# A change to a kernel

A Trainium2 kernel in raw Bass. Each change is traced through the code before it is run; then its result is given, and at the end why.

## The inputs

From the reference program:

~~~python
kernel_name = 'mk_decoder_postln_d1_seqx_r8_0e14db'
~~~

The reference program's inputs, by name, type and shape:

~~~text
x: float32 [32, 56, 128]
ctx_1024: float32 [32, 1500, 128]
L0_attn_w_attn: float32 [128, 384]
L0_attn_b_attn: float32 [384]
L0_attn_w_proj: float32 [128, 128]
L0_attn_b_proj: float32 [128]
L0_xattn_wq: float32 [128, 128]
L0_xattn_wk: float32 [128, 128]
L0_xattn_wv: float32 [128, 128]
L0_xattn_wo: float32 [128, 128]
L0_xattn_rel_bias: float32 [32, 16]
L0_ffn_w1_w: float32 [512, 128]
L0_ffn_w1_s: float32 [512]
L0_ffn_w2_w: float32 [512, 128]
L0_ffn_w2_s: float32 [512]
L0_ffn_h1_w: float32 [512, 512]
L0_ffn_h1_s: float32 [512]
L0_ffn_h2_w: float32 [512, 512]
L0_ffn_h2_s: float32 [512]
L0_ffn_w3_w: float32 [128, 512]
L0_ffn_w3_s: float32 [128]
~~~

## The kernel

This version passes the check below. Parts that the changes do not touch are left out, as marked.

~~~python
from contextlib import ExitStack
import numpy as np
import concourse.bass as bass
from concourse import mybir
F32 = mybir.dt.float32
BF16 = mybir.dt.bfloat16
ALU = mybir.AluOpType
ACT = mybir.ActivationFunctionType
AX = mybir.AxisListType
B, T, C, S = 32, 56, 128, 1500
H, DH = 16, 8
HID = 512
P = 128
EPS = 1e-5
TOK = B * T
GB = 8
NG = B // GB
GT = GB * T
TT = 2 * T
NTG = GT // TT
PAIRS = H // 2
SLOTS = 6
KPART = (0, 1, 2, 0, 1, 0)
QPART = (0, 0, 0, 1, 1, 2)
STEP = SLOTS + 1
LANES = 2 * DH
M_ROW = STEP * LANES - 1
AUG = M_ROW + 3
HT = H * T
HALF = HT // 2
ST = -(-S // P)
CH = 500
NCH = S // CH
BOUND = (0, S - 2 * 512, S - 512, S)
FIRST_CH = BOUND[1]
RING = 3
SA_K = 2
SPARE = 2
Q_LOAD = 16 * SLOTS
BODY = 6
HEAD_START = 8
NEAR = 146
URANGE = NEAR + T - 1
VG = 6
A_COLS, B_COLS = 3 * T, 2 * T
PIECES = 5
E_RING = 4
ST_BANKS, MAX_BANKS = 3, 3
MASKED = -10000000000.0
LOWEST = -3.0e38
TWO_ONES = float(np.array([0x3F803F80], np.uint32).view(np.float32)[0])
def st_rows(j):
    return min(P, S - j * P)
class Shared:
    pass
def stack_rows(slot, first=0, lanes=LANES):
    return slice(STEP * first + slot, STEP * (first + lanes - 1) + slot + 1, STEP)
def stack_k(sp, d, m, u, signal, part=None):
    r = u % RING
    for slot, i in enumerate(KPART):
        if part is not None and i != part:
            continue
        sp.dma_start(m.kst[stack_rows(slot), r, :, :],
                     m.kparts[r, i, :, :].rearrange("(l p) s -> l p s", p=PAIRS)).then_inc(signal, 16)
def stack_q(sp, d, m, n, u, signal, slots=range(SLOTS)):
    for slot in slots:
        i = QPART[slot]
        sp.dma_start(m.qst[stack_rows(slot), u % RING, :, :].rearrange("l p c -> l (p c)"),
                     m.qparts[i, bass.ds(n, 1), :, :].rearrange("n l c -> (n l) c")).then_inc(signal, 16)
def store_q(sp, m, g):
    for i in range(3):
        for a in range(2):
            half = m.qparts[i, g * GB:(g + 1) * GB, DH * a:DH * (a + 1), :]
            sp.dma_start(half.rearrange("n l (p c) -> (l p) n c", c=TT)[:, :, a * T:(a + 1) * T],
                         m.qpart[a * C // 2:(a + 1) * C // 2, i, g * GT:(g + 1) * GT].rearrange(
                             "c (n t) -> c n t", t=T)).then_inc(m.s_qd[g], 16)
def max_scores(nc, m, dst, r, c, p):
    lo, hi = BOUND[c], BOUND[c + 1]
    return nc.tensor.matmul(dst[0:TT, 0:hi - lo], m.qst[0:M_ROW, r, p, :], m.kst[0:M_ROW, r, p, lo:hi],
                            start=True, stop=True)
def reduce_scores(nc, m, src, r, c, p):
    if c == 0:
        return nc.vector.tensor_tensor_reduce(
            out=m.near_out[:, p % MAX_BANKS, :], in0=src[0:TT, 0:FIRST_CH], in1=m.near_nat[:, p, :],
            scale=1.0, scalar=LOWEST, op0=ALU.add, op1=ALU.max, accum_out=m.cmax[:, r, 0, p:p + 1])
    return nc.vector.tensor_reduce(m.cmax[:, r, c, p:p + 1], src[0:TT, 0:BOUND[c + 1] - BOUND[c]], AX.X, ALU.max)
def self_attention_block(nc, d, m):
    with ExitStack() as ctx:
        sem = lambda n: ctx.enter_context(nc.semaphore("sa_" + n))
        sb = lambda n, sh, dt=F32: ctx.enter_context(nc.sbuf_tensor(n, sh, dt))
# ... lines 91 to 110 left out
        ps = ctx.enter_context(nc.psum_tensor("sa_ps", [P, 8, 512], F32))
# ... lines 112 to 122 left out
        K_AT, K_BANK = {1: 0, 5: 1}, (6, 2)
        NEAR_AT = {7: 0, 8: 1}
        def schedule(stages):
            number = {"pt": 2, "x1": 4, 6: 5}
            for tau in range(NG + 5):
                yield tau, "start"
                for st in stages:
                    if 0 <= tau - number.get(st, st) < NG:
                        yield tau - number.get(st, st), st
        NIN, NLD = 16 * 4, 16 * 5
# ... lines 133 to 145 left out
            def clear_q(g):
                zeros = m.qst[:, :, :, :].rearrange("k r p c -> k (r p c)").rearrange("k (i z) -> k i z", i=3)
                sp.dma_start(m.qparts[:, g * GB:(g + 1) * GB, :, :].rearrange("i n l c -> (n l) i c"),
                             zeros).then_inc(s_qz[g], 16)
# ... lines 150 to 157 left out
            def store_k(n):
                sp.wait_ge(s_kr, 3 * n + 3)
                for i in range(3):
                    sp.dma_start(m.kparts[n, i, :, :], kpart[:, i, :]).then_inc(s_kw, 16)
# ... lines 162 to 205 left out
        def _(pe):
            pe.wait_ge(s_ur, 32)
            nc.tensor.matmul(ps[0:H, 5, 0:URANGE], rel[:, :], onehot[:, :], start=True, stop=True).then_inc(s_u, 1)
            for g, st in schedule((5, 1, 3, 4, 0, 2, 6)):
                if st == "start" and g in K_AT:
                    n = K_AT[g]
                    pe.wait_ge(s_wk, 16)
# ... lines 213 to 215 left out
                    for c in range(NCH):
                        if n and c == 0:
                            pe.wait_ge(s_kf, 3 * n)
                        if c == 2:
# ... lines 220 to 224 left out
                if (g, st) == (1, "start"):
                    pe.wait_ge(s_ld, NLD)
                if st == "start" and g in NEAR_AT:
                    i = NEAR_AT[g]
                    pe.wait_ge(s_un, 32)
# ... lines 230 to 261 left out
                if st == 2:
                    pe.wait_ge(s_p, g + 1)
                    if g:
                        pe.wait_ge(s_pte, g)
                    else:
                        pe.wait_ge(s_ue, 1)
                    for b in range(GB):
                        mm = nc.tensor.transpose(ps[0:T, 5, b * T:(b + 1) * T], sc[:, g, b, :], m.ident[0:T, 0:T])
                    mm.then_inc(s_pt, 1)
                if st == 3:
                    pe.wait_ge(s_pte, g + 1)
                    pe.wait_ge(s_ve, g + 1)
                    if g:
                        pe.wait_ge(s_oe, g)
                    else:
                        pe.wait_ge(s_kf, 3)
                    for b in range(GB):
# ... lines 279 to 303 left out
        def _(act):
# ... lines 305 to 308 left out
            for g, st in schedule((5, 3, 1, "pt", 4, 0, 6)):
                if st == "start" and g in NEAR_AT:
                    i = NEAR_AT[g]
                    cols = slice(i * 4 * TT, (i + 1) * 4 * TT)
                    act.wait_ge(s_nt, i + 1)
                    nc.scalar.copy(m.near_t0[:, cols], ps[:, 2, 0:4 * TT]).then_inc(s_nte, 1)
                    nc.scalar.copy(m.near_t1[:, cols], ps[0:NEAR - P, 3, 0:4 * TT]).then_inc(s_nte, 1)
                if st == "start" and g in K_AT:
                    n = K_AT[g]
                    if n:
# ... lines 319 to 354 left out
            def link(ins):
                count[0] += 1
                ins.then_inc(s_ch, 1)
                dve.wait_ge(s_ch, count[0])
# ... lines 359 to 420 left out
def feed_forward(nc, d, m, ctx, ps, ca):
    KC = HID // P
    sem = lambda n: ctx.enter_context(nc.semaphore("ff_" + n))
    sb = lambda n, sh, dt=F32: ctx.enter_context(nc.sbuf_tensor(n, sh, dt))
# ... lines 425 to 430 left out
    LAST = RING * PAIRS * S // 2
# ... lines 432 to 445 left out
    NLD = 16 * 10
    f = Shared()
    BANKS = 6
# ... lines 449 to 452 left out
    Y_BANK, T_BANK = (0, 1, 2, 1), 0
    def bank(n):
        return 2 + (n + 1) % BANKS
    def free(pe, n):
        if bank(n) == 2 and n < BANKS:
            pe.wait_ge(s_ye, 3)
        if bank(n) == 6 and n < BANKS:
            pe.wait_ge(ca.s_xr, B)
        if bank(n) == 7 and n < BANKS:
            pe.wait_ge(ca.s_dr, B)
        if n >= BANKS:
            kind, g, o, w = items[n - BANKS]
            s = {("in", 0): s_g, ("in", 1): s_u, ("h1", 0): s_h1, ("h2", 0): s_h2}[kind, w]
            pe.wait_ge(s, g * KC + o + 1)
    def loads(sp):
        for dst, src in ((w1, "w1"), (w2, "w2")):
            sp.dma_start(dst, d[src]).then_inc(s_ld, 16)
        for i in range(4):
            sp.dma_start(scales[:, i, :], d["scales"][i]).then_inc(s_ld, 16)
        sp.dma_start(s3[:, :], d["s3"].broadcast_to([TT, C])).then_inc(s_ld, 16)
        for dst, src in ((h1, "h1"), (h2, "h2"), (w3, "w3")):
            sp.dma_start(dst, d[src].rearrange("(k p) n -> p k n", p=P)).then_inc(s_ld, 16)
    def stores(sp):
        for g in range(NG):
            sp.wait_ge(s_o, g + 1)
            sp.dma_start(d["out"][g * GT:(g + 1) * GT, :].rearrange("(i p) c -> p i c", p=TT),
                         res[:, g, :, :]).then_inc(s_out, 16)
        sp.wait_ge(s_out, 16 * NG)
    def constants(pool):
        nc.gpsimd.memset(eps[:, :], EPS).then_inc(s_eps, 1)
    def project(pe, g):
        if g == 0:
            pe.wait_ge(m.s_wo, 16)
            pe.wait_ge(m.s_mr, B * PAIRS * NCH)
        if g == 3:
            pe.wait_ge(s_ye, 2)
        pe.wait_ge(ca.s_xh, 2 * GB * (g + 1))
        for i in range(NTG):
            t0 = g * GT + i * TT
            for k in range(2):
                mm = nc.tensor.matmul(ps[0:TT, Y_BANK[g], i * C:(i + 1) * C], m.xh[:, k, t0:t0 + TT],
                                      m.wo[:, k, :], start=(k == 0), stop=(k == 1))
        mm.then_inc(s_y, 1)
    def tensor(pe):
        def transposes(g):
            pe.wait_ge(s_x2, g + 1)
            if g:
                pe.wait_ge(s_te, g)
            for i in range(NTG):
                mm = nc.tensor.transpose(ps[:, T_BANK, i * TT:(i + 1) * TT], x2[:, g, i, :], m.ident[0:TT, 0:TT])
            mm.then_inc(s_t, 1)
        def product(n):
            kind, g, o, w = items[n]
            free(pe, n)
            if kind == "in":
                pe.wait_ge(s_te, g + 1)
                mm = nc.tensor.matmul(ps[:, bank(n), 0:GT], (w1, w2)[w][:, o * P:(o + 1) * P], x2t[:, g, :],
                                      start=True, stop=True)
            else:
                weights, src, s = (h1, ha, s_u) if kind == "h1" else (h2, hb, s_h1)
                pe.wait_ge(s, (g + 1) * KC)
                for k in range(KC):
                    mm = nc.tensor.matmul(ps[:, bank(n), 0:GT], weights[:, k, o * P:(o + 1) * P], src[:, k, g, :],
                                          start=(k == 0), stop=(k == KC - 1))
            mm.then_inc(s_mm, 1)
        def output(g):
            pe.wait_ge(s_h2, (g + 1) * KC)
            if g >= 2:
                pe.wait_ge(s_y3e, g - 1)
            for i in range(NTG):
                for k in range(KC):
                    mm = nc.tensor.matmul(ps[0:TT, g % 2, i * C:(i + 1) * C], ha[:, k, g, i * TT:(i + 1) * TT],
                                          w3[:, k, :], start=(k == 0), stop=(k == KC - 1))
            mm.then_inc(s_y3, 1)
        transposes(0)
        pe.wait_ge(s_ld, NLD)
        for g in range(NG):
            for n in range(2 * KC * g, 2 * KC * (g + 1)):
                product(n)
                if n == 2 * KC * g + KC and g + 1 < NG:
                    transposes(g + 1)
            if g == 0:
                project(pe, 3)
        for n in range(2 * KC * NG, 3 * KC * NG):
            product(n)
        for g in range(NG):
            for n in range(KC * (3 * NG + g), KC * (3 * NG + g + 1)):
                product(n)
            if g:
                output(g - 1)
        output(NG - 1)
    def deviation(act, g, last=0):
        if (g, last) == (0, 0):
            act.wait_ge(s_eps, 1)
        act.wait_ge(s_var, last + g + 1)
        nc.scalar.activation(sd[:, g, :], mv[:, g, :, 1], ACT.Sqrt, bias=eps[:, 0:1]).then_inc(s_sd, 1)
    def scalar(act):
        def transposed(g):
            act.wait_ge(s_t, g + 1)
            nc.scalar.copy(x2t[:, g, :], ps[:, T_BANK, 0:GT]).then_inc(s_te, 1)
        transposed(0)
        act.wait_ge(s_ld, NLD)
        for g in range(NG):
            for o in range(KC):
                n = number["in", g, o, 0]
                act.wait_ge(s_mm, n + 1)
                if g * KC + o >= 2:
                    act.wait_ge(s_u, g * KC + o - 1)
                nc.scalar.activation(gate[:, o % 2, :], ps[:, bank(n), 0:GT], ACT.Silu,
                                     scale=scales[:, 0, o:o + 1]).then_inc(s_g, 1)
                if o == KC // 2 and g + 1 < NG:
                    transposed(g + 1)
            if g + 2 < NG:
                deviation(act, g + 2)
        for kind, row, dst, s in (("h1", 2, hb, s_h1), ("h2", 3, ha, s_h2)):
            for g in range(NG):
                for o in range(KC):
                    n = number[kind, g, o, 0]
                    act.wait_ge(s_mm, n + 1)
                    nc.scalar.activation(dst[:, o, g, :], ps[:, bank(n), 0:GT], ACT.Gelu,
                                         scale=scales[:, row, o:o + 1]).then_inc(s, 1)
                if kind == "h2" and g:
                    deviation(act, g - 1, NG)
        deviation(act, NG - 1, NG)
    count = [0]
    def link(dve, ins):
        count[0] += 1
        ins.then_inc(s_ch, 1)
        dve.wait_ge(s_ch, count[0])
    def residual(dve, g):
        dve.wait_ge(s_y, g + 1)
        nc.vector.tensor_tensor(res[:, g, :, :].rearrange("p i c -> p (i c)"), ps[0:TT, Y_BANK[g], :],
                                res[:, g, :, :].rearrange("p i c -> p (i c)"), ALU.add).then_inc(s_ye, 1)
        dve.wait_ge(s_ye, g + 1)
    def moments(dve, g):
        for i in range(NTG):
            ins = nc.vector.bn_stats(stats[:, g, i, :], res[:, g, i, :])
        link(dve, ins)
        for i in range(NTG):
            ins = nc.vector.bn_aggr(mv[:, g, i, :], stats[:, g, i, :])
        ins.then_inc(s_var, 1)
    def scaled(dve, g, dst, done, last=0):
        dve.wait_ge(s_sd, last + g + 1)
        link(dve, nc.vector.reciprocal(rstd[:, g, :], sd[:, g, :]))
        for i in range(NTG):
            ins = nc.vector.tensor_scalar(dst[:, g, i, :], res[:, g, i, :], mv[:, g, i, 0:1],
                                          rstd[:, g, i:i + 1], ALU.subtract, ALU.mult)
        ins.then_inc(done, 1)
    def vector(dve):
        dve.wait_ge(s_ld, NLD)
        for g in range(NG):
            for o in range(KC):
                n = number["in", g, o, 1]
                dve.wait_ge(s_mm, n + 1)
                dve.wait_ge(s_g, g * KC + o + 1)
                nc.vector.scalar_tensor_tensor(out=ha[:, o, g, :], in0=ps[:, bank(n), 0:GT],
                                               scalar=scales[:, 1, o:o + 1], in1=gate[:, o % 2, :],
                                               op0=ALU.mult, op1=ALU.mult).then_inc(s_u, 1)
            if g == 1:
                residual(dve, 3)
            if g + 2 < NG:
                moments(dve, g + 2)
                scaled(dve, g + 2, x2, s_x2)
        for g in range(NG):
            dve.wait_ge(s_y3, g + 1)
            nc.vector.tensor_tensor(y3[:, g % 2, :, :], ps[0:TT, g % 2, :].rearrange("p (i c) -> p i c", i=NTG),
                                    s3[:, :].unsqueeze(1).broadcast_to([TT, NTG, C]), ALU.mult).then_inc(s_y3e, 1)
            dve.wait_ge(s_y3e, g + 1)
            link(dve, nc.vector.tensor_tensor(res[:, g, :, :], y3[:, g % 2, :, :], x2[:, g, :, :], ALU.add))
            moments(dve, g)
            scaled(dve, g, res, s_o, NG)
    f.loads, f.stores, f.constants, f.project, f.tensor = loads, stores, constants, project, tensor
    f.deviation, f.scalar, f.residual, f.moments, f.vector = deviation, scalar, residual, moments, vector
    f.scaled = lambda dve, g: scaled(dve, g, x2, s_x2)
    return f
def cross_attention_and_feed_forward_block(nc, d, m):
    with ExitStack() as ctx:
        sem = lambda n: ctx.enter_context(nc.semaphore("ca_" + n))
        sb = lambda n, sh, dt=F32: ctx.enter_context(nc.sbuf_tensor(n, sh, dt))
        wk, wv, sel, ctxt = m.wk, m.wv, m.sel, m.ctxt
        k_left, kpart = sb("k_left", [C, S]), sb("kpart", [C, 3, S], BF16)
        e_sb = sb("e_sb", [P, E_RING, HT])
        nm3, nmp, ident_b = sb("nm3", [TT, 3, PAIRS], BF16), sb("nmp", [3 * PAIRS, TT], BF16), sb("ident_b", [TT, TT], BF16)
        x_sb, den, rec = sb("x_sb", [P, PIECES * T]), sb("den", [P, PIECES * T]), sb("rec", [P, PIECES * T])
        own, x_own = sb("own", [P, PIECES]), sb("x_own", [P, PIECES * T])
        ps = ctx.enter_context(nc.psum_tensor("ps", [P, 8, 512], F32))
        max_ps, st_ps, pv_ps, misc = ps[:, 0:3, :], ps[:, 3:6, :], ps[:, 6, :], ps[:, 7, :]
        nm_ps = pv_ps[:, 512 - 2 * PAIRS:512].rearrange("q (i p) -> q i p", i=2)
        s_own = sem("own")
        s_ctx = m.s_ctx
        s_kw, s_q = [sem(f"kw{i}") for i in range(3)], [sem(f"q{r}") for r in range(RING)]
        s_md = [sem(f"md{r}") for r in range(2)]
        s_mx, s_mr = m.s_mx, m.s_mr
        s_st, s_kp, s_vp, s_nt, s_pv, s_dn = (sem(n) for n in ("st", "kp", "vp", "nt", "pv", "dn"))
        s_kf, s_ve, s_ex, s_xr, s_nr, s_dr = (sem(n) for n in ("kf", "ve", "ex", "xr", "nr", "dr"))
        s_kr, s_k3, s_ro, s_n0, s_n1, s_n2, s_ib = (sem(n) for n in ("kr", "k3", "ro", "n0", "n1", "n2", "ib"))
        s_nb, s_nm, s_rc, s_xo, s_xh, s_kz = (sem(n) for n in ("nb", "nm", "rc", "xo", "xh", "kz"))
        ca = Shared()
        ca.s_xr, ca.s_dr, ca.s_xh, ca.kpart = s_xr, s_dr, s_xh, kpart
        f = feed_forward(nc, d, m, ctx, ps, ca)
        block = ctx.enter_context(nc.Block())
        def batch(g, u):
            return BODY * g + u
        def run(iteration):
            def whole(eng):
                for b in range(FIRST, B + 1):
                    iteration(0, b)
            return whole
        def filled(g, n, ring, step):
            return BODY // ring * step * g + step * (n // ring + 1)
        def later(g, n):
            return SA_K <= n < B
        def wait(eng, s, v):
            if not isinstance(v, int) or v > 0:
                eng.wait_ge(s, v)
        def live(g, n):
            return not isinstance(g, int) or 0 <= n < B
        FIRST = -2
        M0 = ST - HEAD_START // 2
        CHUNKS = PAIRS * NCH
        PROJECT = {(B - 1, 2): 0, (B - 1, 4): 1, (B, 1): 2}
        PAIRED = ST // 2
        NMT = M0 + 1
        MISC = {8: ("v", 0, 2), NMT: ("nmt", 0, 1), 10: ("v", 1, 2), 0: ("k", 0, 3), 1: ("v", 2, 1),
                3: ("k", 1, 3), 5: ("k", 2, 3), 7: ("den", 0, -1)}
        LATE, AT_ONCE = (1, 3, 5), (0, 2)
        NM, REC_A, REC_B, XH = M0 - 1, 8, 9, 11
        def max_items(g, u, j):
            for i in range(2):
                lag, n = (1, 2 * (j + ST - M0) + i) if j < M0 else (2, 2 * (j - M0) + i)
                if live(g, u + lag):
                    yield lag, n, n // PAIRS, n % PAIRS
        def max_order(g, u, j):
            items = list(max_items(g, u, j))
            if j == ST - 1:
                return items[:1]
            if j == 0:
                return [(lag - 1, n, c, p) for lag, n, c, p in list(max_items(g, u - 1, ST - 1))[1:]] + items
            return items
        def reduce_order(g, u, j):
            if j == 0:
                return max_order(g, u, 0)[:-1]
            return (max_order(g, u, 0)[-1:] if j == 1 else []) + max_order(g, u, j)
        def misc_user(g, u, j):
            user = MISC.get(j)
            if (u, j) == (FIRST + 1, 0):
                user = None
            if (u, j) == (FIRST + 1, 2):
                user = ("k", 0, 3)
            return user if user and (later if user[0] == "k" else live)(g, u + user[2]) else None
        def misc_free(pe, g, u, j):
            for back in range(1, 4 * ST):
                uu, jj = u + (j - back) // ST, (j - back) % ST
                user = misc_user(g, uu, jj)
                if user:
                    kind, part, lag = user
                    n = batch(g, uu + lag)
                    if kind == "k":
                        pe.wait_ge(s_kf, 3 * (n - SA_K) + part + 1)
                    elif kind == "v":
                        pe.wait_ge(s_ve, 3 * n + part + 1)
                    else:
                        pe.wait_ge(s_dr if kind == "den" else s_nr, n + 1)
                    return
        @block.tensor
        def _(pe):
            def scores(g, u, j):
                if j == 0:
                    pe.wait_ge(s_md[u % 2], filled(g, u, 2, 16))
                K = st_rows(j)
                for h in range(2):
                    w = 2 * (batch(g, u) * ST + j) + h
                    wait(pe, s_ex, w - ST_BANKS + 1)
                    for p in range(4):
                        mm = nc.tensor.matmul(st_ps[0:K, w % ST_BANKS, p * TT:(p + 1) * TT],
                                              m.kst[0:AUG, u % RING, 4 * h + p, j * P:j * P + K],
                                              m.qst[0:AUG, u % RING, 4 * h + p, :],
                                              start=True, stop=True)
                    mm.then_inc(s_st, 1)
            def max_chunk(g, u, item):
                lag, n, c, p = item
                r = (u + lag) % RING
                if n == 0:
                    if later(g, u + lag):
                        pe.wait_ge(s_q[r], filled(g, u + lag - SA_K, RING, Q_LOAD))
                    else:
                        pe.wait_ge(m.s_ql[r], Q_LOAD)
                    pe.wait_ge(m.s_kl[r], filled(g, u + lag, RING, 96))
                wait(pe, s_mr, batch(g, u + lag) * CHUNKS + n - MAX_BANKS + 1)
                max_scores(nc, m, max_ps[:, n % MAX_BANKS, :], r, c, p).then_inc(s_mx, 1)
            def value_pair(g, u, t):
                n = batch(g, u)
                wait(pe, s_ex, 2 * (n * ST + t + 2))
                if t == 0:
                    wait(pe, s_xr, n)
                    wait(pe, s_ve, 3 * n + 3)
                for j in (t, t + 1):
                    K = st_rows(j)
                    for q in range(4):
                        nc.tensor.matmul(pv_ps[32 * q:32 * q + 32, 0:A_COLS],
                                         m.vals[0:K, u % 2, j, 32 * q:32 * q + 32],
                                         e_sb[0:K, j % E_RING, q * A_COLS:(q + 1) * A_COLS],
                                         start=(j == 0), stop=(j == ST - 1), skip_group_check=True)
                for j in (t, t + 1):
                    K = st_rows(j)
                    for i in range(2):
                        q = i + 2 * (j % 2)
                        off = 4 * A_COLS + i * B_COLS
                        mm = nc.tensor.matmul(pv_ps[32 * q:32 * q + 32, A_COLS:A_COLS + B_COLS],
                                              m.vals[0:K, u % 2, j, 32 * (4 + i):32 * (5 + i)],
                                              e_sb[0:K, j % E_RING, off:off + B_COLS],
                                              start=False, stop=(j >= ST - 2), skip_group_check=True)
                mm.then_inc(s_pv, 1)
            def iteration(g, u):
                for j in range(ST):
                    if live(g, u):
                        scores(g, u, j)
                    chunks = max_order(g, u, j)
                    if chunks:
                        max_chunk(g, u, chunks[0])
                    if j == NMT and live(g, u + 1):
                        pe.wait_ge(s_nm, batch(g, u + 1) + 1)
                    pv = (g, u - 1, ST - 2) if j == 1 else (g, u, j - 3)
                    if j % 2 and live(g, pv[1]):
                        value_pair(*pv)
                    user = misc_user(g, u, j)
                    if user and user[0] == "nmt":
                        misc_free(pe, g, u, j)
                        pe.wait_ge(s_ib, 1)
                        nc.tensor.matmul(misc[0:3 * PAIRS, 0:TT], nm3[:, :, :].rearrange("q i p -> q (i p)"),
                                         ident_b[:, :], start=True, stop=True).then_inc(s_nt, 1)
                    for item in chunks[1:]:
                        max_chunk(g, u, item)
                    if (u, j) in PROJECT:
                        f.project(pe, PROJECT[u, j])
                    if not user or user[0] == "nmt":
                        continue
                    kind, part, lag = user
                    if u < 0:
                        pe.wait_ge(m.s_w, 16 * 3)
                    misc_free(pe, g, u, j)
                    n, r = batch(g, u + lag), (u + lag) % RING
                    if kind in ("k", "v") and part == 0:
                        pe.wait_ge(s_ctx[r], filled(g, u + lag, RING, 16))
                    if kind == "k":
                        nc.tensor.matmul(misc[:, 0:CH], wk[:, :], ctxt[:, r, part * CH:(part + 1) * CH],
                                         start=True, stop=True).then_inc(s_kp, 1)
                    if kind == "v":
                        for i in range(4):
                            t = 4 * part + i
                            mm = nc.tensor.matmul(misc[0:st_rows(t), i * C:(i + 1) * C],
                                                  ctxt[:, r, t * P:t * P + st_rows(t)], wv[:, :],
                                                  start=True, stop=True)
                        mm.then_inc(s_vp, 1)
                    if kind == "den":
                        pe.wait_ge(s_xr, n + 1)
                        nc.tensor.matmul(misc[:, 0:A_COLS], sel[:, 0, :], x_sb[:, 0:A_COLS], start=True, stop=True)
                        nc.tensor.matmul(misc[:, A_COLS:A_COLS + B_COLS], sel[:, 1, :],
                                         x_sb[:, A_COLS:A_COLS + B_COLS], start=True, stop=True).then_inc(s_dn, 1)
            run(iteration)(pe)
            f.tensor(pe)
        @block.vector
        def _(dve):
            def iteration(g, u):
                b = batch(g, u)
                for j in range(ST):
                    if j < 2 and live(g, u):
                        for h in range(2):
                            w = 2 * (b * ST + j) + h
                            dve.wait_ge(s_st, w + 1)
                            if j == 0:
                                t, near = st_ps[:, w % ST_BANKS, 0:HALF], m.near_t0[:, h * HALF:(h + 1) * HALF]
                            else:
                                t = st_ps[0:NEAR - P, w % ST_BANKS, 0:HALF].rearrange("p (h t) -> p h t", t=T)
                                t = t[:, :, T - NEAR + P:T]
                                near = m.near_t1[:, h * HALF:(h + 1) * HALF].rearrange("p (h t) -> p h t", t=T)
                                near = near[:, :, T - NEAR + P:T]
                            nc.vector.tensor_tensor(t, t, near, ALU.add).then_inc(s_nb, 1)
                    if (u, j) == (B - 1, 6):
                        for grp in range(2):
                            f.residual(dve, grp)
                            f.moments(dve, grp)
                    if (u, j) == (B, 0):
                        f.scaled(dve, 0)
                        f.scaled(dve, 1)
                        f.residual(dve, 2)
                    if j == XH and live(g, u - 1):
                        dve.wait_ge(s_ro, b)
                        dve.wait_ge(s_rc, 2 * b)
                        nc.vector.tensor_tensor(rec[:, :], x_own[:, :], rec[:, :], ALU.mult).then_inc(s_xo, 1)
                    for lag, n, c, p in reduce_order(g, u, j):
                        dve.wait_ge(s_mx, (b + lag) * CHUNKS + n + 1)
                        reduce_scores(nc, m, max_ps[:, n % MAX_BANKS, :], (u + lag) % 2, c, p).then_inc(s_mr, 1)
                    if j == NM and live(g, u + 1):
                        dve.wait_ge(s_mr, (b + 2) * CHUNKS)
                        wait(dve, s_nt, b + 1)
                        wait(dve, s_nm, b + 1)
                        nc.vector.tensor_reduce(nm_ps[0:TT, 0, :], m.cmax[:, (u + 1) % 2, :, :].rearrange("q c p -> q p c"),
                                                AX.X, ALU.max, negate=True).then_inc(s_n0, 1)
                        dve.wait_ge(s_n0, b + 2)
                        nc.vector.tensor_copy(nm3[:, 0, :], nm_ps[0:TT, 0, :]).then_inc(s_n1, 1)
                        dve.wait_ge(s_n1, 2 * b + 3)
                        nc.vector.tensor_tensor(nm_ps[0:TT, 1, :], nm_ps[0:TT, 0, :], nm3[:, 0, :], ALU.subtract).then_inc(s_n1, 1)
                        dve.wait_ge(s_n1, 2 * b + 4)
                        nc.vector.tensor_copy(nm3[:, 1, :], nm_ps[0:TT, 1, :]).then_inc(s_n2, 1)
                        dve.wait_ge(s_n2, b + 2)
                        nc.vector.tensor_tensor(nm3[:, 2, :], nm_ps[0:TT, 1, :], nm3[:, 1, :], ALU.subtract).then_inc(s_nm, 1)
                    if live(g, u - 1):
                        if j == REC_A:
                            dve.wait_ge(s_dr, b)
                            wait(dve, s_xh, 2 * (b - 1))
                            nc.vector.reciprocal(rec[:, 0:A_COLS], den[:, 0:A_COLS]).then_inc(s_rc, 1)
                        if j == REC_B:
                            nc.vector.reciprocal(rec[:, A_COLS:A_COLS + B_COLS],
                                                 den[:, A_COLS:A_COLS + B_COLS]).then_inc(s_rc, 1)
                        if j == XH:
                            dve.wait_ge(s_xo, b)
                            for i, (lo, hi) in enumerate(((0, A_COLS), (A_COLS, A_COLS + B_COLS))):
                                nc.vector.tensor_reduce(m.xh[:, i, bass.ds((b - 1) * T, T)],
                                                        rec[:, lo:hi].rearrange("p (i t) -> p t i", t=T),
                                                        AX.X, ALU.add).then_inc(s_xh, 1)
            run(iteration)(dve)
            f.vector(dve)
        @block.scalar
        def _(act):
            def v_copy(n, u, c):
                act.wait_ge(s_vp, 3 * n + c + 1)
                src = misc[:, :].rearrange("p (i n) -> p i n", i=4)
                dst = m.vals[:, u % 2, 4 * c:4 * c + 4, :]
                nc.scalar.copy(dst[:, :, 0:128].rearrange("p i (g n) -> p i g n", g=4)[:, :, :, 0:24],
                               src[:, :, 0:96].rearrange("p i (g n) -> p i g n", g=4))
                nc.scalar.copy(dst[:, :, 128:192].rearrange("p i (g n) -> p i g n", g=2)[:, :, :, 0:16],
                               src[:, :, 96:128].rearrange("p i (g n) -> p i g n", g=2)).then_inc(s_ve, 1)
            def first_of_k(g, u, j):
                kind, part, lag = misc_user(g, u, j)
                n = batch(g, u + lag)
                act.wait_ge(s_kp, 3 * (n - SA_K) + part + 1)
                if n > SA_K:
                    act.wait_ge(s_k3, 3 * (n - SA_K - 1) + part + 1)
                if part == 0:
                    wait(act, s_kw[0], 16 * (n - SA_K))
                nc.scalar.copy(kpart[:, 0, part * CH:(part + 1) * CH], misc[:, 0:CH])
            def rest_of_k(part):
                cols = slice(part * CH, (part + 1) * CH)
                nc.scalar.copy(k_left[:, cols], misc[:, 0:CH]).then_inc(s_kf, 1)
            def late_copies(g, u, j):
                u, j = (u, j) if j >= 0 else (u - 1, j + ST)
                user = misc_user(g, u, j)
                if user and user[0] == "v" and j in LATE:
                    v_copy(batch(g, u + user[2]), u + user[2], user[1])
                if user and user[0] == "k" and j not in AT_ONCE:
                    if j in LATE:
                        first_of_k(g, u, j)
                    rest_of_k(user[1])
            def iteration(g, u):
                b = batch(g, u)
                for j in range(ST):
                    if live(g, u):
                        K = st_rows(j)
                        wait(act, s_pv, b * PAIRED + j // 2 - 1)
                        for h in range(2):
                            w = 2 * (b * ST + j) + h
                            if j < 2:
                                act.wait_ge(s_nb, 4 * b + 2 * j + h + 1)
# ... lines 917 to 919 left out
                            if h == 0:
                                late_copies(g, u, j - 1)
                    else:
                        late_copies(g, u, j - 1)
                    if (u, j) == (B, 0):
                        f.deviation(act, 0)
                        f.deviation(act, 1)
                    if j == 1 and live(g, u - 1):
                        act.wait_ge(s_pv, b * PAIRED)
                        wait(act, s_ro, b - 1)
                        nc.scalar.copy(x_sb[:, :], pv_ps[:, 0:PIECES * T]).then_inc(s_xr, 1)
                    user = misc_user(g, u, j)
                    if user:
                        kind, part, lag = user
                        n = batch(g, u + lag)
                        if kind == "k" and j not in LATE:
                            first_of_k(g, u, j)
                            if j in AT_ONCE:
                                rest_of_k(part)
                        if kind == "v" and j not in LATE:
                            v_copy(n, u + lag, part)
                        if kind == "nmt":
                            act.wait_ge(s_nt, n + 1)
                            if live(g, u):
                                act.wait_ge(s_md[u % 2], filled(g, u, 2, 16))
                            nc.scalar.copy(nmp[:, :], misc[0:3 * PAIRS, 0:TT]).then_inc(s_nr, 1)
                        if kind == "den":
                            act.wait_ge(s_dn, n + 1)
                            wait(act, s_rc, 2 * n)
                            nc.scalar.copy(den[:, :], misc[:, 0:PIECES * T]).then_inc(s_dr, 1)
            run(iteration)(act)
            f.scalar(act)
# ... lines 952 to 973 left out
            def iteration(g, u):
                b = batch(g, u)
                if live(g, u - 1):
                    pool.wait_ge(s_xr, b)
                    wait(pool, s_xo, b - 1)
                    nc.gpsimd.tensor_tensor(x_own[:, :].rearrange("p (i t) -> p i t", t=T),
                                            x_sb[:, :].rearrange("p (i t) -> p i t", t=T),
                                            own[:, :].unsqueeze(2).broadcast_to([P, PIECES, T]),
                                            ALU.mult).then_inc(s_ro, 1)
                split_k(g, u, 0)
                split_k(g, u, 1)
                split_k(g, u, 2)
            run(iteration)(pool)
        @block.sync
        def _(sp):
            def load_ctx(n, u):
                sp.dma_start(ctxt[:, u % RING, :], d["ctxT"][bass.ds(n * C, C), :]).then_inc(s_ctx[u % RING], 16)
            def store_k(u, i):
                sp.dma_start(m.kparts[u % RING, i, :, :], kpart[:, i, :]).then_inc(s_kw[i], 16)
            def send_rows(g, u):
                sp.wait_ge(s_nr, batch(g, u) + 2)
                sp.dma_start(m.qst[M_ROW:AUG, (u + 1) % RING, :, :],
                             nmp[:, :]).then_inc(s_md[(u + 1) % 2], 16)
            def iteration(g, u):
                b = batch(g, u)
                if u == FIRST + 1:
                    send_rows(g, u)
                if later(g, u + 2):
                    wait(sp, s_st, 2 * b * ST)
                    if u + 2 == SPARE:
                        sp.wait_ge(s_kz, 32)
# ... lines 1005 to 1009 left out
                if u == B - 1:
                    sp.wait_ge(s_vp, 3 * B)
                    sp.wait_ge(s_st, 2 * (B - 2) * ST)
                    f.loads(sp)
                if live(g, u + 4) and u > FIRST:
                    if live(g, u + 1):
                        sp.wait_ge(s_vp, 3 * (b + 2))
                    load_ctx(b + 4, u + 4)
                if later(g, u + 3):
                    sp.wait_ge(s_kf, 3 * (u + 4 - SA_K))
                    store_k(u + 3, 0)
                if live(g, u + 1) and u > FIRST + 1:
                    send_rows(g, u)
                if later(g, u + 3):
# ... lines 1024 to 1026 left out
                    store_k(u + 3, 2)
            load_ctx(FIRST + 4, FIRST + 4)
            sp.dma_start(m.wo[:, :, :], d["wo"]).then_inc(m.s_wo, 16)
            sp.dma_start(own[:, :], d["own"]).then_inc(s_own, 16)
# ... lines 1031 to 1038 left out
def build(nc, d):
    with ExitStack() as ctx:
        sb = lambda n, sh, dt=F32: ctx.enter_context(nc.sbuf_tensor(n, sh, dt))
# ... lines 1042 to 1046 left out
        m.s_qd = [ctx.enter_context(nc.semaphore(f"qd{g}")) for g in range(NG)]
        m.s_ql = [ctx.enter_context(nc.semaphore(f"ql{n}")) for n in range(SA_K)]
        m.s_kl = [ctx.enter_context(nc.semaphore(f"kl{r}")) for r in range(RING)]
        m.s_ctx = [ctx.enter_context(nc.semaphore(f"ctx{r}")) for r in range(RING)]
        m.s_w = ctx.enter_context(nc.semaphore("w"))
        m.s_mx, m.s_mr = ctx.enter_context(nc.semaphore("mx")), ctx.enter_context(nc.semaphore("mr"))
        m.s_wo = ctx.enter_context(nc.semaphore("wo_ready"))
# ... lines 1054 to 1057 left out
        with ExitStack() as inner:
            ib = lambda n, sh, dt=F32: inner.enter_context(nc.sbuf_tensor(n, sh, dt))
# ... lines 1060 to 1064 left out
            m.near_out, m.cmax = ib("near_out", [TT, MAX_BANKS, FIRST_CH], BF16), ib("cmax", [TT, 2, NCH, PAIRS])
            m.vals = ib("vals", [P, 2, ST, 32 * VG])
            self_attention_block(nc, d, m)
            cross_attention_and_feed_forward_block(nc, d, m)
def _bucket_start():
    return [1, 2, 3, 4, 5, 6, 7, 8, 12, 16, 23, 32, 46, 64, 91]
def _onehot():
    starts = _bucket_start()
    out = np.zeros((32, URANGE), np.float32)
    for u in range(URANGE):
        r = u - (T - 1)
        out[(16 if r > 0 else 0) + sum(abs(r) >= x for x in starts), u] += 1.0
        out[31, u] -= 1.0
    return out
def _selectors():
    out = np.zeros((2, P, P), np.float32)
    for q in range(4):
        out[0, 32 * q + 31, 32 * q:32 * q + 32] = 1.0
        for r in (q % 2, q % 2 + 2):
            out[1, 32 * r + 31, 32 * q:32 * q + 32] = 1.0
    return out
def _by_pair(w):
    return np.asarray(w).reshape(C, PAIRS, 2, DH).transpose(0, 2, 3, 1).reshape(C, C)
def _wo_rows(wo):
    out = np.zeros((P, 2, C), wo.dtype)
    rows = wo.reshape(H, DH, C)
    for q in range(4):
        for k in range(3):
            out[32 * q + 8 * k:32 * q + 8 * k + 8, 0] = rows[3 * q + k]
        for k in range(2):
            out[32 * q + 8 * k:32 * q + 8 * k + 8, 1] = rows[12 + 2 * (q % 2) + k]
    return out
def _own():
    out = np.zeros((P, PIECES), np.float32)
    for row in range(P):
        for i in range(PIECES):
            out[row, i] = row % 32 // 8 == (i if i < 3 else i - 3)
    return out
def kernel(x, ctx_1024, L0_attn_w_attn, L0_attn_b_attn, L0_attn_w_proj, L0_attn_b_proj, L0_xattn_wq, L0_xattn_wk,
# ... lines 1104 to 1126 left out
    for name, a in arrays.items():
        a = np.ascontiguousarray(a)
        ins[f"in_{name}"] = a
        d[name] = nc.dram_tensor(f"in_{name}", a.shape, mybir.dt.from_np(a.dtype), kind="ExternalInput").ap()
    d["out"] = nc.dram_tensor("out", (TOK, C), F32, kind="ExternalOutput").ap()
    d["skew"] = nc.dram_tensor("skew", (H, T, URANGE), F32, kind="Internal").ap()
    d["qslots"] = nc.dram_tensor("qslots", (2, SLOTS, C // 2, TOK), BF16, kind="Internal").ap()
    d["kparts"] = nc.dram_tensor("kparts", (RING, 2, 3, C // 2, S), BF16, kind="Internal").ap()
# ... lines 1135 to 1138 left out
~~~

## The check

Each version is built for the chip and then run in the instruction-level simulator with its race detector on. The run must end, and the outputs must be finite and agree with the reference within bounds. A version can fail by a data race, a semaphore race, a deadlock, NaN or inf, wrong values, a read of memory that it has not written, or a refusal by the build. The simulator fills memory that was never written with NaN and refuses most reads of bytes that still belong to an earlier tile. The race detector takes semaphore waits and drains, with what follows from them, as order. Queue order serves between TensorE's matmuls and transposes, except in the row-tile case below; on another engine it does not order a compute instruction's write after an earlier compute instruction's read, whatever the distance. It also counts as data races, when nothing orders them, two engines on one PSUM bank and 32-partition quadrant, reads included; two matmuls from different row tiles of one tiling mode into one bank and quadrant; and two Pool instructions in which different Q7 cores both read or both write the same 16 partitions, the cores being counted from each operand's start partition. A wait on an engine's compute instruction covers its earlier compute instructions. Most reads of SBUF or PSUM bytes last written under another tensor's name are refused, padding included.

## Change 1, to the kernel above

~~~diff
--- before.py
+++ after.py
@@ -673,13 +673,15 @@
         PROJECT = {(B - 1, 2): 0, (B - 1, 4): 1, (B, 1): 2}
         PAIRED = ST // 2
         NMT = M0 + 1
-        MISC = {8: ("v", 0, 2), NMT: ("nmt", 0, 1), 10: ("v", 1, 2), 0: ("k", 0, 3), 1: ("v", 2, 1),
-                3: ("k", 1, 3), 5: ("k", 2, 3), 7: ("den", 0, -1)}
-        LATE, AT_ONCE = (1, 3, 5), (0, 2)
+        MISC = {0: ("k", 0, 3), 2: ("v", 2, 1), 5: ("k", 1, 3), 7: ("den", 0, -1), 8: ("k", 2, 3),
+                NMT: ("nmt", 0, 1), 10: ("v", 0, 2), 11: ("v", 1, 2)}
+        LATE, AT_ONCE = (5, 10), (0, 3, 8)
+        MANY = {8: 1, 9: 1, 10: 2, 11: 2, 0: 2, 1: 1, 2: 2, 3: 1, 4: 2, 5: 4, 6: 2, 7: 4}
         NM, REC_A, REC_B, XH = M0 - 1, 8, 9, 11
         def max_items(g, u, j):
-            for i in range(2):
-                lag, n = (1, 2 * (j + ST - M0) + i) if j < M0 else (2, 2 * (j - M0) + i)
+            lag = 1 if j < M0 else 2
+            first = sum(MANY[(M0 + i) % ST] for i in range((j - M0) % ST))
+            for n in range(first, first + MANY[j]):
                 if live(g, u + lag):
                     yield lag, n, n // PAIRS, n % PAIRS
         def max_order(g, u, j):
@@ -697,7 +699,7 @@
             user = MISC.get(j)
             if (u, j) == (FIRST + 1, 0):
                 user = None
-            if (u, j) == (FIRST + 1, 2):
+            if (u, j) == (FIRST + 1, 3):
                 user = ("k", 0, 3)
             return user if user and (later if user[0] == "k" else live)(g, u + user[2]) else None
         def misc_free(pe, g, u, j):
~~~

### Trace

1. Diff, in order.
 (a) `MISC` moves the users of `misc` (PSUM bank 7): k0 stays at j=0, v2 1→2, k1 3→5, den stays at 7, k2 5→8, nmt stays at 9, v0 8→10, v1 10→11.
 (b) `LATE` becomes (5, 10) and `AT_ONCE` (0, 3, 8): where ACT copies `misc` out.
 (c) `MANY` and `max_items`: uneven max chunks per j, banks 0-2, semaphores s_mx and s_mr.
 (d) `misc_user`: at u=-1 the special k0 moves from j=2 to j=3.

2. Constants: ST=12, M0=8, NMT=9, CHUNKS=24, PAIRED=6, FIRST=-2, `MAX_BANKS`=3. `MANY` in order 8..11, 0..7 is 1,1,2,2,2,1,2,1,2,4,2,4, which sums to 24. Chunks: j=8: 0; 9: 1; 10: 2,3; 11: 4,5; 0: 6,7; 1: 8; 2: 9,10; 3: 11; 4: 12,13; 5: 14-17; 6: 18,19; 7: 20-23. Lag 2 applies for j≥8 and lag 1 below, so an iteration's j=11 and the next one's j=0 name the same batch. Each chunk appears once.

3. Does the shift in `max_order` still work? At j=11 only `items[:1]` = 4 is issued. At j=0 the order is 5,6,7. `reduce_order` gives 5,6 at j=0 and 7,8 at j=1. PE and DVE therefore run the same sequence, which the counts `(b + lag) * CHUNKS + n + 1` need. At u=-2 chunks start at j=8 for batch 0; at u=30 j≥8 yields nothing, so (31,0) is empty on both engines.

4. Can four chunks at one j deadlock with three banks? PE waits `n - MAX_BANKS + 1`. At j=5, chunk 17 needs reduce 14; DVE at j=5 has nothing ahead of reduce 14, and its s_mx has fired. At j=7, chunk 23 needs reduce 20, likewise free. At j=0, chunk 7 needs reduces up to 4, done at DVE (u-1,11). DVE at j=1 waits for scores of j=1, which PE issues after chunk 7. Chunk 8 needs reduce 5, done at j=0. Chunk 10 at j=2 needs reduce 7, which follows the near adds of j=1; those need only scores(1). No cycle. Each reuse of a bank also waits for its reader, which closes the collision, and s_mx(n+3) implies s_mr(n), which orders the `near_out` slots.

5. Bank 6 holds both `pv_ps` and `nm_ps`. DVE writes `nm_ps` at j=7 after reduce 23. On PE at j=7 the order is chunk 20, `value_pair(u,4)`, then 21-23. The Trainium skill on TensorE states that matmuls start and complete in program order, so s_mx of 23 covers the value pair. The next pair is at j=9, behind `pe.wait_ge(s_nm, ...)`. Different engines never meet on bank 6 there. `dve.wait_ge(s_mr, (b + 2) * CHUNKS)` is reached with chunk 23 at that very j, so `cmax` is complete.

6. ACT's copies for the new places. k0 (0): first and rest at once. k1 (5, late): `late_copies` at j=6 runs `first_of_k` and `rest_of_k`. k2 (8): not late, at once, so both run. v2 (2) and v1 (11): direct `v_copy`. v0 (10, late): copied once, at j=11. Special k0 (-1,3): at once, both. No user is copied twice or missed; `late_copies` at the following j=0 sees v1 at 11, which is not late. s_kf advances 0,1,2 and s_ve v0,v1,v2 per batch, in the order the thresholds assume.

7. `misc_free` chain, middle trip: k0 waits for v1 of (u-1,11), s_ve; v2 waits for k0, s_kf; k1 waits for v2; den waits for k1; k2 waits for den, s_dr; nmt waits for k2; v0 waits for nmt, s_nr; v1 waits for v0, s_ve. Could v1 at j=11 hang? v0's copy comes after exp (11,0), whose scores PE issued at the top of j=11. ACT's s_pv wait there is b*6+4, reached by the pair of j=9. PE's pair at j=11 needs exps only through tile 9. It proceeds. den at j=7 needs the k1 copy at ACT j=6, which needs scores(6) and s_pv b*6+2, both past.

8. First trips: (-2,10) v0 has no earlier user; (-2,11) v1 waits s_ve 1; (-1,2) v2 waits s_ve 2; (-1,3) k0 waits s_ve 3, with ctx slot 2 loaded before the loop. `first_of_k` has n=2, so no s_k3 wait and a zero s_kw wait. SP stands at `send_rows` of u=-1 until s_nr=1, from ACT (-1,9). Nothing in k0, k1, k2, v2 or nmt before that needs a later SP instruction. Then SP waits s_vp 3 and s_kf 3, both already given.

9. Does `vals` get overwritten early? v0 of batch u+2 writes tiles 0-3 of slot u%2; their readers are the pairs at j=3,5. v1 writes tiles 4-7; readers are at 7 and 9. v2 at (u+1,2) writes 8-11; readers are at (u,11) and (u+1,1). Each copy waits s_vp of a matmul issued after those pairs. The new values are complete before `wait(pe, s_ve, 3 * n + 3)` at j=3. Tile 11 has 92 rows, yet `v_copy` reads 128 partitions of `misc`; v1 earlier filled all 512 columns on 128 partitions, so nothing unwritten is read, and the matmul takes only K=92.

10. `ctxt`: the load into slot (u+1)%3 waits `3 * (b + 2)` on s_vp, which includes v2 at (u,2). That slot's k reads were at (u-2,0..8), earlier on PE. k0 of batch u+4 comes at (u+1,0) and waits for it. No change breaks this.

11. `kpart` and `k_left`: each part's `first_of_k` waits for s_k3 of the previous batch, part 0 also for s_kw[0]. SP's store of part 0 waits for all three s_kf counts, now complete at (u,8), still before nmt at (u,9), so SP's `store_k` then `send_rows` makes no cycle. `split_k`'s own waits and the SP lines for parts 1 and 2 are partly left out; the counts and part order they could use are unchanged.

12. Tail: `project(0)` at (31,2) writes bank 0 after s_mr 768; the last chunk is at (30,7). `f.loads` waits s_vp 96, now PE (30,2), after chunk 10, whose wait implies reduce 7, so all c=0 reads of `near_nat` are over. Old placement had issued through chunk 11; batch 31's kst and qst slots are still being read in both placements, and batch 29's are released by s_st 720. The aliasing lines are left out.

13. Weighing: no fault was found. The riskiest new access is v1's matmul at j=11, directly after the late v0 copy; `pe.wait_ge(s_ve, 3 * n + part + 1)` closes it. The four chunks at j=7 next to `nm_ps` are closed by s_mx order and the s_nm wait. The residual risk lies in unseen split and alias lines. The forecast is a pass.

Verdict before the run: it passes the check (chance of passing: 88 in 100).

### Result

The version passed the check. It also gave the right result on a Trainium2 chip.

## Why change 1 passed

A near version failed with a data race:

~~~text
PsumBankConflict: PSUM bank conflict (core 0): DVE WRITE(ps) and the earlier PE WRITE(ps) both use PSUM bank 6, partitions 0-31, and nothing orders them: the earlier instruction is PE instruction #371 and engine DVE is only synchronized with PE instructions through #362.
Prior Instruction I-987 :  PE Matmult out=[dt.float32@ps_set+3240:[[4096, 32], [1, 112]]] in=[dt.float32@e_sb_set+672:[[3584, 128], [1, 112]], dt.float32@vals_set+896:[[4608, 128], [1, 32]]] start_tensor_calc=False stop_tensor_calc=False tile_size=(128, 32) tile_position=(0, 0) 
[cut]
~~~

From that version to this one:

~~~diff
--- before.py
+++ after.py
@@ -674,9 +674,9 @@
         PAIRED = ST // 2
         NMT = M0 + 1
-        MISC = {0: ("k", 0, 3), 2: ("k", 1, 3), 3: ("den", 0, -1), 4: ("v", 2, 1), 6: ("k", 2, 3),
-                8: ("v", 0, 2), NMT: ("nmt", 0, 1), 10: ("v", 1, 2)}
-        LATE, AT_ONCE = (), (3, 5, 6)
-        MANY = {8: 3, 9: 1, 10: 3, 11: 1, 0: 2, 1: 1, 2: 3, 3: 3, 4: 2, 5: 1, 6: 3, 7: 1}
-        NM, REC_A, REC_B, XH = M0 - 1, 4, 8, 11
+        MISC = {0: ("k", 0, 3), 2: ("v", 2, 1), 5: ("k", 1, 3), 7: ("den", 0, -1), 8: ("k", 2, 3),
+                NMT: ("nmt", 0, 1), 10: ("v", 0, 2), 11: ("v", 1, 2)}
+        LATE, AT_ONCE = (5, 10), (0, 3, 8)
+        MANY = {8: 1, 9: 1, 10: 2, 11: 2, 0: 2, 1: 1, 2: 2, 3: 1, 4: 2, 5: 4, 6: 2, 7: 4}
+        NM, REC_A, REC_B, XH = M0 - 1, 8, 9, 11
         def max_items(g, u, j):
             lag = 1 if j < M0 else 2
@@ -698,8 +698,8 @@
         def misc_user(g, u, j):
             user = MISC.get(j)
-            if u == FIRST + 1 and j in (0, 2):
+            if (u, j) == (FIRST + 1, 0):
                 user = None
-            if u == FIRST + 1 and j in (3, 5):
-                user = ("k", (j - 3) // 2, 3)
+            if (u, j) == (FIRST + 1, 3):
+                user = ("k", 0, 3)
             return user if user and (later if user[0] == "k" else live)(g, u + user[2]) else None
         def misc_free(pe, g, u, j):
~~~

The tightest place is bank 6 at j=7. `value_pair(u, 4)` writes `pv_ps`, and DVE then writes `nm_ps`, which shares the bank. The pair raises `s_pv`, but DVE never waits on it. DVE's only cover is `dve.wait_ge(s_mx, (b + lag) * CHUNKS + n + 1)` for chunks 21 to 23. It counts only if PE issues chunk 23 after the pair, through `for item in chunks[1:]:`. Here `MANY` gives j=7 four chunks: 20 precedes the pair and 21-23 follow it. In the other direction, `pe.wait_ge(s_nm, ...)` guards the pair at j=9.

The near version has `7: 1`. Chunk 23 is then `chunks[0]`, issued before the pair, so its s_mx covers nothing of the pair. The message fits. Output offset 3240 is 6·512+168, bank 6 from column A_COLS. vals offset 896 is 4·192+128, tile 4. So the write is the first B matmul of `value_pair(0, 4)`. #371 lies nine after #362: likely chunk 23, then eight A matmuls, then this one. The DVE instruction is not named; likely it is the `nm_ps` reduce at j=7 of u=0.

The deciding rules come from the check (a wait on an engine's compute instruction covers its earlier compute instructions) and from the Trainium skill's PSUM page (guard by bank and quadrant).

The trace in hindsight. The forecast was right. Step 5 decided it: "s_mx of 23 covers the value pair", with the issue order chunk 20, pair, 21-23, which recounts correctly. Step 13 ranks v1's matmul at j=11 first and the `nm_ps` place second; the near run shows that the second was the place that breaks in a close variant. Steps 11 and 12 rested partly on left-out lines (`split_k`, the stores of parts 1 and 2, the aliasing). The pass settles those doubts for the checker, and the chip run gave the right result.

To carry over. When work is redistributed between steps of a software pipeline, check whether a semaphore on one PE item was also covering a write to a shared PSUM bank on whose own semaphore the other engine never waits, and whether that item is still issued after the write.
